# A change to a kernel

A Trainium2 kernel in raw Bass. Each change is traced through the code before it is run; then its result is given, and at the end why.

## The inputs

From the reference program:

~~~python
kernel_name = 'mk_gnn_resnorm_d4_gnn_r16_9bc49c'
~~~

The reference program's inputs, by name, type and shape:

~~~text
x: float32 [3125, 128]
src: int32 [50000]
dst: int32 [50000]
edge_attr_128: float32 [50000, 128]
edge_weight: float32 [50000]
L0_gnn_W1: float32 [128, 128]
L0_gnn_b1: float32 [128]
L0_gnn_W2: float32 [128, 128]
L0_gnn_b2: float32 [128]
L0_gnn_W3: float32 [128, 128]
L0_gnn_b3: float32 [128]
L1_gnn_weight_l: float32 [128, 128]
L1_gnn_weight_r: float32 [128, 128]
L1_gnn_att: float32 [1, 4, 32]
L1_gnn_bias: float32 [128]
L2_gnn_W_f: float32 [384, 128]
L2_gnn_b_f: float32 [128]
L2_gnn_W_s: float32 [384, 128]
L2_gnn_b_s: float32 [128]
L3_gnn_conv_W: float32 [10, 128, 128]
L3_gnn_conv_b: float32 [10, 128]
L3_gnn_ln_g: float32 [10, 128]
L3_gnn_ln_b: float32 [10, 128]
L3_gnn_res_W: float32 [128, 128]
L3_gnn_res_b: float32 [128]
L3_gnn_res_g: float32 [128]
L3_gnn_res_beta: float32 [128]
~~~

## The kernel

This version passes the check below. Parts that the changes do not touch are left out, as marked.

~~~python
import numpy as np
import concourse.bass as bass
from concourse import mybir
F32 = mybir.dt.float32
I32 = mybir.dt.int32
BF16 = mybir.dt.bfloat16
F32R = mybir.dt.float32r
ALU = mybir.AluOpType
ACT = mybir.ActivationFunctionType
AX = mybir.AxisListType
N = 3125
E = 50000
D = 128
T = 125
# ... lines 15 to 17 left out
EB = 512
PARTS = 3
# ... lines 20 to 34 left out
class Semaphores:
    def __init__(self, nc):
        self.nc, self.taken, self.c, self.stages = nc, [], {}, 0
    def take(self, name):
        self.taken.append(self.nc.alloc_semaphore(name))
        return self.taken[-1]
# ... lines 41 to 88 left out
def edge_lanes(nc, c, d, x_src, x_dst, x_w, x, columns):
    from contextlib import ExitStack
    with ExitStack() as ctx:
# ... lines 92 to 96 left out
        before = c["h_t"][0:ER, 2 * EC:3 * EC].bitcast(I32)
        step = c["h_t"][0:ER, 3 * EC:4 * EC + 1]
        ramp_i = c["h_t"][:, 2400:3040].bitcast(I32)
        spare = columns[:, 1, :, :].rearrange("p s c -> p (s c)")
# ... lines 101 to 132 left out
        earlier = c["dinv_b"][:, 2560:2688]
# ... lines 134 to 150 left out
         s_lt, s_tab, s_p, s_lx, s_xt, s_xc, s_q, s_k) = (c["sems"].take("lanes_" + n) for n in names)
        s_gl = [c["sems"].take(f"lanes_gathered_{k}") for k in range(GC)]
        s_fix = c["sems"].take("lanes_made_local")
# ... lines 154 to 361 left out
         s_af, s_ao, s_t6, s_mb, s_mk, s_d, s_v, s_in, s_rt, s_n, s_t, s_c, s_po, s_of) = (c["sems"].take("build_" + n) for n in names)
# ... lines 363 to 599 left out
        "sems": Semaphores(nc),
# ... lines 601 to 603 left out
        "pair_src": sb("pair_src", [128, KP], I32), "pair_dst": sb("pair_dst_local", [128, KP]),
# ... lines 605 to 614 left out
HEADS, HF = 4, 32
# ... lines 616 to 627 left out
PQ = 4
FILLERS = 6
KP = NU + NS - 1
KP += -KP % 32
NPB = KP // PQ
# ... lines 633 to 635 left out
class EdgePath:
# ... lines 637 to 646 left out
        self.after = sb("pairs_up_to_tile", [NS - 1, 1])
# ... lines 648 to 663 left out
            c["sems"].take("path_" + n) for n in names)
# ... lines 665 to 750 left out
    def vector(self, dve, n):
        c, ps, vec, breaks = self.c, self.ps, self.nc.vector, self.breaks
# ... lines 753 to 775 left out
        if n == 6:
# ... lines 777 to 779 left out
            vec.tensor_copy(c["pair_src"][:, :], ps[:, 0, 0:KP]).then_inc(self.s_dl, 1)
# ... lines 781 to 806 left out
class Layers:
    def __init__(self, nc, c, ctx, tag, weights, vectors, norm, ring=None):
        sb, _ = scope(nc, ctx)
# ... lines 810 to 814 left out
        self.rows = sb(tag + "_vector_rows", [self.nv * L, D])
# ... lines 816 to 821 left out
    def take_weights(self):
        self.s_w = self.c["sems"].take(self.tag + "_weights_loaded")
    def take(self):
        self.s_a = [self.c["sems"].take(f"{self.tag}_adjacency_loaded_{k}") for k in range(2)]
    def make_ring(self, nc, ctx):
        sb, _ = scope(nc, ctx)
        self.ring = sb(self.tag + "_adjacency", [128, 2, NS, BW])
        self.take()
        self.s_first = [self.c["sems"].take(f"{self.tag}_first_adjacency_loaded_{k}") for k in range(FIRST_PARTS)]
# ... lines 831 to 833 left out
    def load_layer(self, eng, l):
        eng.dma_start(self.w[:, l, :], self.weights[l]).then_inc(self.s_w, 16)
        for r, v in enumerate(self.vectors):
            eng.dma_start(self.rows[r * self.L + l:r * self.L + l + 1, :], v[l].unsqueeze(0)).then_inc(self.s_w, 16)
# ... lines 838 to 840 left out
    def begin_ring(self, eng, d):
        for k, sem in enumerate(self.s_first):
# ... lines 843 to 851 left out
class NormTail:
    def __init__(self, nc, c, ctx, tag, other, work):
        sb, _ = scope(nc, ctx)
# ... lines 855 to 858 left out
        (self.s_t, self.s_c, self.s_sq, self.s_vr, self.s_ln, self.s_dv, self.s_o, self.s_e) = (c["sems"].take(f"{tag}_{n}") for n in (
# ... lines 860 to 872 left out
    def scalar(self, act, j):
# ... lines 874 to 882 left out
        self.nc.scalar.activation(sq, self.variance[:, 0:n], ACT.Ln, bias=self.eps[:, 0:1]).then_inc(self.s_ln, 1)
        act.wait_ge(self.s_ln, j + 1)
        self.nc.scalar.activation(sq, sq, ACT.Exp, scale=-0.5).then_inc(self.s_dv, 1)
# ... lines 886 to 892 left out
class NormHead:
    def __init__(self, nc, c, tag):
        self.nc, self.c = nc, c
        (self.s_t, self.s_c, self.s_sq, self.s_vr, self.s_ln, self.s_dv, self.s_o) = (c["sems"].take(f"{tag}_{n}") for n in (
# ... lines 897 to 905 left out
    def tensor_variance(self, pe, j):
        n = SPANS[j][1]
        pe.wait_ge(self.s_sq, j + 1)
        if j >= 2:
            pe.wait_ge(self.s_ln, j - 1)
# ... lines 911 to 917 left out
    def scalar_deviation(self, act, j):
        sq = self.sq[j % 2][:, 0:SPANS[j][1]]
        act.wait_ge(self.s_vr, j + 1)
        self.nc.scalar.activation(sq, self.variance[j % 2][:, 0:SPANS[j][1]], ACT.Ln, bias=self.eps[:, 0:1]).then_inc(self.s_ln, 1)
        act.wait_ge(self.s_ln, j + 1)
        self.nc.scalar.activation(sq, sq, ACT.Exp, scale=-0.5).then_inc(self.s_dv, 1)
# ... lines 924 to 932 left out
class NodesNorm:
    def __init__(self, nc, c, ctx, other, out):
        sb, _ = scope(nc, ctx)
        self.nc, self.c, self.other, self.out = nc, c, other, out
        self.t = sb("norm_work", [128, 2, BW])
        self.rows = sb("out_nodes", [T, 2, WIDE, D])
# ... lines 939 to 941 left out
        self.scale = sb("out_deviation", [T, 2, WIDE])
        (self.s_t, self.s_tt, self.s_m, self.s_c, self.s_sq, self.s_v, self.s_ln, self.s_dv, self.s_o) = (c["sems"].take(f"out_{n}") for n in (
            "sum_ready", "tiles_turned", "features_summed", "tiles_centred", "squares_ready", "squares_summed", "log_ready", "deviation_ready", "tiles_scaled"))
        self.s_st = [c["sems"].take(f"out_stored_{k}") for k in range(2)]
# ... lines 946 to 959 left out
    def scalar(self, act, j):
        rows, _, k = self.tiles(j)
# ... lines 962 to 964 left out
        self.nc.scalar.activation(self.sq[:, 0:k, :], rows, ACT.Square).then_inc(self.s_sq, 1)
# ... lines 966 to 968 left out
        self.nc.scalar.activation(self.scale[:, j % 2, 0:k], self.spread[:, j % 2, 0:k], ACT.Ln, bias=self.eps[0:T, 0:1], scale=1.0 / D).then_inc(self.s_ln, 1)
        act.wait_ge(self.s_ln, j + 1)
        self.nc.scalar.activation(self.scale[:, j % 2, 0:k], self.scale[:, j % 2, 0:k], ACT.Exp, scale=-0.5).then_inc(self.s_dv, 1)
# ... lines 972 to 974 left out
    def vector(self, dve, j):
        rows, turned, k = self.tiles(j)
        vec = self.nc.vector
# ... lines 978 to 982 left out
        vec.scalar_tensor_tensor(rows, self.total[:, j % 2, 0:k].unsqueeze(2).to_broadcast([T, k, D]), -1.0 / D, turned, ALU.mult, ALU.add).then_inc(self.s_c, 1)
        dve.wait_ge(self.s_sq, j + 1)
        if j >= 2:
            dve.wait_ge(self.s_ln, j - 1)
        vec.tensor_reduce(self.spread[:, j % 2, 0:k], self.sq[:, 0:k, :], AX.X, ALU.add).then_inc(self.s_v, 1)
        dve.wait_ge(self.s_dv, j + 1)
        vec.tensor_tensor(rows, rows, self.scale[:, j % 2, 0:k].unsqueeze(2).to_broadcast([T, k, D]), ALU.mult).then_inc(self.s_o, 1)
    def store(self, sp, j):
        s0, k = READY[j][0], len(READY[j])
        sp.wait_ge(self.s_o, j + 1)
        for r in SPREAD:
            sp.dma_start(self.out[s0 * T:(s0 + k) * T, :].rearrange("(s r) f -> r s f", r=T)[r, :, :], self.rows[r, j % 2, 0:k, :]).then_inc(self.s_st[j % 2], 16)
# ... lines 995 to 997 left out
class TablesTail:
    def __init__(self, nc, c, d, ctx, norm, weights, rows, room, path):
        sb, _ = scope(nc, ctx)
        self.nc, self.c, self.norm, self.weights, self.rows, self.table = nc, c, norm, weights, rows, d["h_r"]
# ... lines 1002 to 1005 left out
        self.s_w, self.s_m, self.s_p, self.s_r, self.s_c = (c["sems"].take("gat_" + n) for n in (
            "weights_loaded", "tiles_multiplied", "parts_ready", "rest_ready", "sources_copied"))
        self.s_st = [c["sems"].take(f"gat_sources_stored_{k}") for k in range(2)]
# ... lines 1009 to 1023 left out
    def scalar(self, act, j):
        s0, n = READY[j][0], len(READY[j])
        act.wait_ge(self.s_m, 2 * j + 1)
        self.nc.scalar.copy(self.rows[:, 0, s0:s0 + n, :], self.target[:, 0:n, :]).then_inc(self.s_p, 1)
        for p in (1, 2):
            act.wait_ge(self.s_r, 2 * j + p)
            self.nc.scalar.copy(self.rows[:, p, s0:s0 + n, :], self.rest[:, 0:n, :]).then_inc(self.s_p, 1)
    def vector(self, dve, j):
# ... lines 1032 to 1037 left out
        self.nc.vector.tensor_tensor(self.rest[:, 0:n, :], self.target[:, 0:n, :], self.rows[:, 0, s0:s0 + n, :], ALU.subtract).then_inc(self.s_r, 1)
        dve.wait_ge(self.s_p, 3 * j + 2)
        self.nc.vector.tensor_tensor(self.rest[:, 0:n, :], self.rest[:, 0:n, :], self.rows[:, 1, s0:s0 + n, :], ALU.subtract).then_inc(self.s_r, 1)
# ... lines 1041 to 1048 left out
class Residual:
    FROM, EVERY = 8, 3
    def __init__(self, nc, c, ctx, l):
# ... lines 1052 to 1057 left out
        (self.s_y, self.s_sq, self.s_vr, self.s_ln, self.s_dv, self.s_nm, self.s_o, self.s_x) = (c["sems"].take("identity_" + n) for n in (
# ... lines 1059 to 1078 left out
    def scalar_squares(self, act, n):
        k = self.at(n + 1)
        if k is not None:
# ... lines 1082 to 1085 left out
            self.nc.scalar.activation(self.sq[:, 0:cols], self.ps[:, 0:cols], ACT.Square, bias=self.row[0]).then_inc(self.s_sq, 1)
    def scalar_deviation(self, act, n):
        k = self.at(n)
        if k is not None:
            sq = self.sq[:, 0:SPANS[k][1]]
            act.wait_ge(self.s_vr, k + 1)
            self.nc.scalar.activation(sq, self.variance[:, 0:SPANS[k][1]], ACT.Ln, bias=self.eps[:, 0:1]).then_inc(self.s_ln, 1)
            act.wait_ge(self.s_ln, k + 1)
            self.nc.scalar.activation(sq, sq, ACT.Exp, scale=-0.5).then_inc(self.s_dv, 1)
    def scalar_gelu(self, act, n):
        k = self.at(n)
        if k is not None:
            c0, cols = SPANS[k]
            act.wait_ge(self.s_nm, k + 1)
            self.nc.scalar.activation(self.sum[:, c0:c0 + cols], self.normed[:, 0:cols], ACT.Gelu, bias=self.row[2], scale=self.row[1]).then_inc(self.s_o, 1)
# ... lines 1101 to 1112 left out
def gcn_layers(nc, c, d, ly, tail, path=None, branch=None, nodes=None, tables=None, head=None):
# ... lines 1114 to 1116 left out
    with ExitStack() as ctx:
# ... lines 1118 to 1137 left out
        (s_hm, s_hs, s_bs, s_br, s_cs, s_vt, s_bm, s_vec, s_sq, s_vr, s_dv, s_nm, s_ln, s_out, s_e) = (
            c["sems"].take(f"{tag}_{n}") for n in names)
        s_mr, s_lo = c["sems"].take(f"{tag}_mean_weights_ready"), c["sems"].take(f"{tag}_squares_split")
# ... lines 1141 to 1177 left out
        def _(pe):
# ... lines 1179 to 1183 left out
            nc.tensor.transpose(vp[:, 0:nv * L], ly.rows[:, :], c["ident"][0:nv * L, 0:nv * L]).then_inc(s_vt, 1)
# ... lines 1185 to 1263 left out
        def _(act):
# ... lines 1265 to 1277 left out
            for n, (l, b, c0, cols) in enumerate(blocks):
                row = [vecs[:, r * L + l:r * L + l + 1] for r in range(nv)]
                yk = y[:, n % Y, 0:cols]
                if not norm:
                    act.wait_ge(s_br, n + 1)
                    nc.scalar.activation(c["h_t"][:, c0:c0 + cols], yk, ACT.Relu, bias=row[0]).then_inc(s_out, 1)
# ... lines 1284 to 1291 left out
                nc.scalar.activation(sq[:, 0:cols], yk, ACT.Square, bias=row[0]).then_inc(s_sq, 1)
# ... lines 1293 to 1297 left out
                nc.scalar.activation(sq[:, 0:cols], mp[:, 1, 0:cols], ACT.Ln, bias=eps[:, 0:1]).then_inc(s_ln, 1)
                act.wait_ge(s_ln, n + 1)
                nc.scalar.activation(sq[:, 0:cols], sq[:, 0:cols], ACT.Exp, scale=-0.5).then_inc(s_dv, 1)
                act.wait_ge(s_nm, n + 1)
                nc.scalar.activation(c["h_t"][:, c0:c0 + cols], yb[:, 0:cols], ACT.Gelu, bias=row[2], scale=row[1]).then_inc(s_out, 1)
# ... lines 1303 to 1307 left out
        def _(dve):
# ... lines 1309 to 1328 left out
            def scale(l, b):
# ... lines 1330 to 1393 left out
HOLD = BEHIND + 6
def attention(nc, c, d, att, rows, acc, meanwhile):
    from contextlib import ExitStack
    with ExitStack() as ctx:
        sb, pb = scope(nc, ctx)
        HW = HF + 1
# ... lines 1400 to 1408 left out
        xj = sb("source_rows", [128, HOLD, PQ, D])
# ... lines 1410 to 1412 left out
        oh = sb("att_node_onehot", [128, 4, PQ, T])
# ... lines 1414 to 1430 left out
        scale = sb("carried_scale", [T, HEADS])
        msg = sb("messages", [128, 2, PQ, HEADS, HW])
        p_z = pb("score_terms_psum", [128, 2, 512])
# ... lines 1434 to 1436 left out
        p_a = pb("pair_sum_psum", [128, 2, 512])
# ... lines 1438 to 1442 left out
        (s_in, s_ps, s_at, s_fs, s_fr, s_cl, s_oht, s_far, s_oh, s_z, s_lo, s_u, s_s, s_sc, s_T, s_up, s_lt, s_r, s_rc, s_rn, s_bd,
         s_fl, s_dp, s_c, s_cc, s_hf, s_tp, s_d, s_k, s_kk, s_sl, s_x, s_w, s_wc, s_msg, s_A, s_rs, s_O, s_hv) = (c["sems"].take("att_" + n) for n in names)
        s_g = [c["sems"].take(f"att_sources_gathered_{k}") for k in range(HOLD)]
        s_dr = [c["sems"].take(f"att_node_rows_loaded_{k}") for k in range(4)]
        s_bk = [c["sems"].take(f"att_breaks_loaded_{k}") for k in range(3)]
# ... lines 1448 to 1455 left out
        def _(pool):
            for b in range(NPB):
                if b >= HOLD:
                    pool.wait_ge(s_msg, b - HOLD + 1)
                for q in range(PQ):
                    pool.indirect_dma_start(xj[:, b % HOLD, q, :], None, d["h_r"],
                                            bass.IndirectOffsetOnAxis(ap=c["pair_src"][:, b * PQ + q:b * PQ + q + 1], axis=0)).then_inc(s_g[b % HOLD], 16)
            for b in range(NPB - HOLD, NPB):
                pool.wait_ge(s_g[b % HOLD], 16 * PQ * (b // HOLD + 1))
            for s0, n in GROUPS:
                pool.wait_ge(s_O, min(NU + s0 + n, KP))
# ... lines 1467 to 1491 left out
        def _(pe):
            def terms(b):
                tile = four(nc, pe, c["pair_tile"], b, NS - 1)
                pe.wait_ge(s_oht, b + 1)
                pe.wait_ge(s_g[b % HOLD], 16 * PQ * (b // HOLD + 1))
                if b >= 2:
                    pe.wait_ge(s_u, b - 1)
                for q in range(PQ):
                    o = p_z[:, b % 2, q * 128:(q + 1) * 128]
                    nc.tensor.matmul(o, xj[:, b % HOLD, q, :], c["ident"][:, :], start=True, stop=False, is_transpose=True)
                    for p in range(PARTS):
                        m = nc.tensor.matmul(o, rows[:, p, bass.ds(tile[q], 1), :].rearrange("r o f -> r (o f)"), oht[:, b % 2, q * 128:(q + 1) * 128],
                                             start=False, stop=p == PARTS - 1)
                m.then_inc(s_z, 1)
# ... lines 1506 to 1528 left out
            def weights(s):
# ... lines 1530 to 1533 left out
                if s >= 1:
                    pe.wait_ge(s_wc, PER_SB * s)
                    pe.wait_ge(s_msg, PER_SB * s)
                nc.tensor.transpose(p_w[:, 0:NL], wt[:, :], c["ident"][0:NL, 0:NL]).then_inc(s_w, 1)
            def keep_busy(b):
                s = b // PER_SB
                if s >= 2:
                    pe.wait_ge(s_sc, s - 1)
                for _ in range(FILLERS):
                    nc.tensor.matmul(p_s[:, s % 2, 128:512], rows[:, 0, 0, :], rows[:, 0, 0:3, :].rearrange("r s f -> r (s f)"), start=True, stop=True)
            def scatter(b):
                pe.wait_ge(s_msg, b + 1)
                pe.wait_ge(s_oh, b + 1)
                if b >= LATE:
                    pe.wait_ge(s_O, PQ * (b - 1))
                elif b >= 1:
                    pe.wait_ge(s_O, PQ * b)
                for q in range(PQ):
                    m = nc.tensor.matmul(sums(b)[0:T, q // 2, (q % 2) * SW:(q % 2 + 1) * SW], oh[:, b % 4, q, :],
                                         msg[:, b % 2, q, :, :].rearrange("p h f -> p (h f)"), start=True, stop=True)
                m.then_inc(s_A, 1)
# ... lines 1555 to 1557 left out
            for i in range(NPB + BEHIND + 1):
# ... lines 1559 to 1566 left out
                if 1 <= i < NPB:
                    keep_busy(i - 1)
                if 1 <= i <= NPB:
# ... lines 1570 to 1572 left out
                if i < NPB:
                    terms(i)
        @block.scalar
        def _(act):
            nc.scalar.preload_act_table_set(LOG_EXP)
            def copy_weights(b):
                act.wait_ge(s_w, b // PER_SB + 1)
                if b >= 1:
                    act.wait_ge(s_msg, b)
                if b >= 2:
                    act.wait_ge(s_A, b - 1)
                r = b % PER_SB * PQ
                nc.scalar.copy(msg[:, b % 2, :, :, HF:HW].rearrange("p q h o -> p q (h o)"), p_w[:, 0:NL].rearrange("p (h j) -> p j h", h=HEADS)[:, r:r + PQ, :]
                               ).then_inc(s_wc, 1)
            def onehots(b):
                if b >= 1:
                    act.wait_ge(s_oh, b)
                for q in range(PQ):
                    k = b * PQ + q
                    i = nc.scalar.activation(far[:, q, :], c["ramp"][:, 0:T], ACT.Abs, bias=c["pair_dst"][:, k:k + 1], scale=-1.0)
                i.then_inc(s_far, 1)
                act.wait_ge(s_far, b + 1)
                if b >= 4:
                    act.wait_ge(s_A, b - 3)
                nc.scalar.activation(oh[:, b % 4, :, :], far[:, :, :], ACT.Relu, bias=1.0, scale=-1.0).then_inc(s_oh, 1)
            def sloped(b):
                act.wait_ge(s_z, b + 1)
                if b >= 2:
                    act.wait_ge(s_u, b - 1)
                nc.scalar.activation(low[:, b % 2, :], p_z[:, b % 2, :], ACT.Copy, scale=SLOPE).then_inc(s_lo, 1)
# ... lines 1603 to 1614 left out
            def share(s):
# ... lines 1616 to 1618 left out
                nc.scalar.activation(keep[:, :], drop[:, :], ACT.Exp).then_inc(s_k, 1)
            def exponents(s):
# ... lines 1621 to 1623 left out
                nc.scalar.activation(wt[:, :], df[:, :], ACT.Exp).then_inc(s_x, 1)
            nc.scalar.activation(acc[:, :, :, :].rearrange("r w s f -> r (w s f)"), c["ramp"][0:T, 0:1].to_broadcast([T, 2 * NS * SW]), ACT.Copy, scale=0.0
                                 ).then_inc(s_cl, 1)
            act.wait_ge(s_ps, 1)
            for i in range(NPB + BEHIND):
# ... lines 1629 to 1634 left out
                if 1 <= i <= NPB:
# ... lines 1636 to 1638 left out
                if 0 <= i - BEHIND + AHEAD < NPB:
# ... lines 1640 to 1642 left out
            nc.scalar.activation(c["h_t"][:, :], c["ramp"][:, 0:1].to_broadcast([128, N]), ACT.Copy, scale=0.0)
        @block.vector
        def _(dve):
# ... lines 1646 to 1659 left out
            def onehots_t(b):
                dve.wait_ge(s_dr[b % 4], 16 * (b // 4 + 1))
                if b >= 2:
                    dve.wait_ge(s_z, b - 1)
                vec.tensor_scalar(oht[:, b % 2, :], dr[0:T, b % 4, :], c["lane"][0:T, 0:1], None, ALU.is_equal).then_inc(s_oht, 1)
            def leaky(b):
# ... lines 1666 to 1668 left out
                vec.tensor_tensor(u[:, b % 3, :], low[:, b % 2, :], p_z[:, b % 2, :], ALU.max).then_inc(s_u, 1)
# ... lines 1670 to 1707 left out
            def carried(s):
# ... lines 1709 to 1711 left out
                vec.scalar_tensor_tensor(scale[:, :], p_k, first[:, s:s + 1], others[:, s:s + 1].to_broadcast([T, HEADS]), ALU.mult, ALU.add).then_inc(s_sl, 1)
            def message(b):
                dve.wait_ge(s_wc, b + 1)
                r = b % PER_SB * PQ
                spread = p_w[:, 0:NL].rearrange("p (h j) -> p j h", h=HEADS)[:, r:r + PQ, :]
                vec.tensor_tensor(msg[:, b % 2, :, :, 0:HF], xj[:, b % HOLD, :, :].rearrange("p q (h f) -> p q h f", h=HEADS),
                                  spread.unsqueeze(3).to_broadcast([128, PQ, HEADS, HF]), ALU.mult).then_inc(s_msg, 1)
            def merge(b):
                tile = four(nc, dve, c["pair_tile"], b, NS - 1)
                s = b // PER_SB
                dve.wait_ge(s_A, b + 1)
                carries = b % PER_SB == 0 and b
                if carries:
                    dve.wait_ge(s_sl, s + 1)
                    dve.wait_ge(s_O, PQ * b)
                    for w in range(2):
                        heads = acc[:, w, bass.ds(tile[0], 1), :].rearrange("r o (h f) -> r (o h) f", h=HEADS)
                        vec.tensor_tensor(heads, heads, scale[:, :].unsqueeze(2).to_broadcast([T, HEADS, HW]), ALU.mult).then_inc(s_rs, 1)
                for q in range(PQ):
                    k = b * PQ + q
                    dve.wait_ge(s_O, k - 1) if k >= 2 else dve.wait_ge(s_cl, 1)
                    if carries and q < 2:
                        dve.wait_ge(s_rs, 2 * s)
                    o = acc[:, q % 2, bass.ds(tile[q], 1), :].rearrange("r o f -> r (o f)")
                    vec.tensor_tensor(o, o, sums(b)[0:T, q // 2, (q % 2) * SW:(q % 2 + 1) * SW], ALU.add).then_inc(s_O, 1)
            onehots_t(0)
            for i in range(NPB + BEHIND + 1):
                if BEHIND <= i < NPB + BEHIND:
                    message(i - BEHIND)
                if 1 <= i <= NPB:
# ... lines 1742 to 1744 left out
                if i + 1 < NPB:
# ... lines 1746 to 1750 left out
                if i > BEHIND:
                    merge(i - BEHIND - 1)
                if at(i, 2) is not None:
                    maxima(at(i, 2))
class Bridge:
    def __init__(self, nc, c, ctx):
        sb, _ = scope(nc, ctx)
        self.w = sb("gate_node_weights", [128, 2, 2 * D])
        self.bias = sb("gate_bias", [T, 2 * D])
        self.att_bias = sb("attention_bias", [128, 1])
        self.s_w, self.s_n = (c["sems"].take("bridge_" + n) for n in ("weights_loaded", "weights_negated"))
    def load(self, eng, nc, w_f, w_s, b_f, b_s, att_bias):
# ... lines 1763 to 1765 left out
        eng.dma_start(self.bias[:, 0:D], b_f.unsqueeze(0).to_broadcast([T, D])).then_inc(self.s_w, 16)
        eng.dma_start(self.bias[:, D:2 * D], b_s.unsqueeze(0).to_broadcast([T, D])).then_inc(self.s_w, 16)
# ... lines 1768 to 1770 left out
GROUPS = [(s, min(4, NS - s)) for s in range(0, NS, 4)]
def bridge_and_gate(nc, c, d, br, acc, rows, ea, w_f, w_s, ly, room):
    from contextlib import ExitStack
    with ExitStack() as ctx:
        sb, pb = scope(nc, ctx)
        HW, W, NG_ = HF + 1, 2 * D, len(GROUPS)
        near, wide = room
        out = near[0:T, 0:2 * 4 * W].rearrange("r (k s f) -> r k s f", k=2, s=4)
        y = near[0:T, 8 * W:8 * W + 8 * D].rearrange("r (k s f) -> r k s f", k=2, s=4)
        t = near[:, 8 * W + 8 * D:8 * W + 8 * D + 2 * CW].rearrange("f (k c) -> f k c", k=2)
        we = sb("edge_weights", [128, W])
        xj = near[:, 0:4 * PQ * W].rearrange("p (k q f) -> p k q f", k=4, q=PQ)
# ... lines 1783 to 1785 left out
        oh = sb("gate_node_onehot", [128, 4, PQ, T])
        oht = sb("gate_node_onehot_t", [T, 2, PQ * 128], BF16)
        z = wide[:, N:N + 2 * PQ * W].rearrange("p (k q f) -> p k q f", k=2, q=PQ)
        ab = sb("gate_core_abs", [128, PQ, W])
        sp_ = sb("gate_core_softplus", [128, PQ, W])
        msg = sb("gate_messages", [128, 2, PQ, D])
        odd = wide[:, 0:N]
        den = sb("weight_sum", [T, 2, 4, HEADS])
        inv = sb("weight_sum_inverse", [T, 2, 4, HEADS])
        sq = sb("norm1_squares", [128, 2, CW])
        eps = sb("norm1_eps", [128, 1])
# ... lines 1797 to 1802 stand in the diff
        p_src = [banks[0:T, k:k + 2, :].rearrange("r a (b f) -> r (a b) f", b=2) for k in (4, 6)]
        p_tgt = [p_src[1], p_src[0]]
        stage = [out[:, 0, :, :], out[:, 1, :, :], ab[0:T, :, :], sp_[0:T, :, :]]
        p_e, p_a = banks[:, 0, :], banks[:, 1, :]
        places = banks[:, 1, PQ * T:PQ * T + 3 * PQ]
# ... lines 1808 to 1815 stand in the diff
        (s_e, s_sg, s_si, s_y, s_tt, s_t, s_c, s_sq, s_vr, s_l1, s_dv, s_o, s_mt, s_ms, s_sc, s_p0, s_r, s_p1, s_p2) = (
            c["sems"].take("bridge_" + n) for n in names)
        s_st = [c["sems"].take(f"bridge_sources_stored_{k}") for k in range(4)]
        names = ("weights_loaded", "weights_negated", "sums_cleared", "onehot", "onehot_t", "edge_t", "edge_t_copied",
                 "core_sum", "core_sum_read", "core_abs", "core_exp", "log", "softplus", "gate", "messages", "pair_sums", "node_sums", "columns_summed",
                 "places_copied", "first_columns_summed")
        (s_w, s_wn, s_cl, s_oh, s_oht, s_eT, s_et, s_z, s_zr, s_ab, s_ex, s_ln, s_sp, s_gt, s_msg, s_A, s_O, s_fin, s_pl, s_fp) = (
# ... lines 1823 to 1832 stand in the diff
            for r in SPREAD:
                queue.dma_start(d["p_src"][s0 * T:(s0 + n) * T, :].rearrange("(s r) f -> r s f", r=T)[r, :, :], stage[g % 4][r, 0:n, :]).then_inc(s_st[g % 4], 16)
        @block.gpsimd
        def _(pool):
            pool.wait_ge(s_y, NG_)
            nc.gpsimd.memset(odd[:, :], 0.0).then_inc(s_cl, 1)
            for k in range(4):
                pool.wait_ge(s_st[k], 32 * len(range(k, NG_, 4)))
            for b in range(NPB):
                if b >= 4:
# ... lines 1843 to 1851 stand in the diff
                nc.gpsimd.tensor_tensor(c["h_t"][:, c0:c0 + n], c["h_t"][:, c0:c0 + n], odd[:, c0:c0 + n], ALU.add).then_inc(s_fp, 1)
            pool.wait_ge(s_fp, NSP - 1)
        @block.sync
        def _(sp):
            def edges(b):
# ... lines 1857 to 1864 left out
                for q in range(PQ):
                    sp.dma_start(e_n[:, k, q, :], ea[bass.ds(first[q], 128), :]).then_inc(s_ed[k], 16)
            sp.dma_start(we[:, 0:D], w_f[2 * D:3 * D, :]).then_inc(s_w, 16)
            sp.dma_start(we[:, D:W], w_s[2 * D:3 * D, :]).then_inc(s_w, 16)
# ... lines 1869 to 1872 left out
            for b in range(4, NPB):
# ... lines 1874 to 1877 left out
            for b in range(NPB - 4, NPB):
# ... lines 1879 to 1881 left out
        def _(pe):
# ... lines 1883 to 1920 left out
            def transposes(b):
# ... lines 1922 to 1924 left out
                for q in range(PQ):
                    m = nc.tensor.transpose(p_e[:, q * 128:(q + 1) * 128], e_n[:, b % 4, q, :], c["ident"][:, :])
                m.then_inc(s_eT, 1)
            def core(b):
# ... lines 1929 to 1935 left out
                if b >= CORES:
                    pe.wait_ge(s_msg, b - CORES + 1)
                for q in range(PQ):
                    o = p_z[:, b % CORES, q // 2, (q % 2) * W:(q % 2 + 1) * W]
                    nc.tensor.matmul(o, e_t[:, b % 2, q * 128:(q + 1) * 128], we[:, :], start=True, stop=False)
                    for p in range(PARTS):
# ... lines 1942 to 1958 stand in the diff
                    center(i)
                if there(i + 1):
                    turn(i + 1)
                if i == 2:
# ... lines 1963 to 1972 left out
            core(0)
            for b in range(NPB):
                if b + 2 < NPB:
                    transposes(b + 2)
# ... lines 1977 to 1988 stand in the diff
            def squares(g):
                cols = GROUPS[g][1] * T
                act.wait_ge(s_c, g + 1)
                if g >= 2:
                    act.wait_ge(s_o, g - 1)
                nc.scalar.activation(sq[:, g % 2, 0:cols], p_c[:, g % 2, 0:cols], ACT.Square).then_inc(s_sq, 1)
            def deviation(g):
                cols = GROUPS[g][1] * T
                act.wait_ge(s_vr, g + 1)
                nc.scalar.activation(sq[:, g % 2, 0:cols], p_v[:, 0:cols], ACT.Ln, bias=eps[:, 0:1]).then_inc(s_l1, 1)
                act.wait_ge(s_l1, g + 1)
                nc.scalar.activation(sq[:, g % 2, 0:cols], sq[:, g % 2, 0:cols], ACT.Exp, scale=-0.5).then_inc(s_dv, 1)
            def first_part(g):
                s0, n = GROUPS[g]
                act.wait_ge(s_mt, g + 1)
                nc.scalar.copy(rows[:, 0, s0:s0 + n, :], p_tgt[g % 2][:, 0:n, :]).then_inc(s_p0, 1)
            def second_part(g):
                s0, n = GROUPS[g]
                act.wait_ge(s_r, g + 1)
                nc.scalar.copy(rows[:, 1, s0:s0 + n, :], full[:, g % 3, 0:n, :]).then_inc(s_p1, 1)
            def copy_edges(b):
                act.wait_ge(s_eT, b + 1)
                if b >= 2:
# ... lines 2012 to 2019 stand in the diff
                    squares(i)
                if there(i - 3) and (i - 3) % 2:
                    store(act, i - 3)
                if there(i):
                    deviation(i)
            for g in range(NG_ + 1):
                if there(g):
                    first_part(g)
                if there(g - 1):
                    second_part(g - 1)
# ... lines 2030 to 2048 stand in the diff
            vec.memset(eps[:, :], EPS).then_inc(s_e, 1)
            def normed(g):
                s0, n = GROUPS[g]
                a = acc[:, 0, s0:s0 + n, :].rearrange("r s (h f) -> r s h f", h=HEADS)
# ... lines 2053 to 2071 left out
            def biased(g):
# ... lines 2073 to 2076 left out
                vec.tensor_tensor(stage[g % 4][:, 0:n, :], p_src[g % 2][:, 0:n, :], br.bias[:, :].unsqueeze(1).to_broadcast([T, n, W]), ALU.add).then_inc(s_sc, 1)
            def rest(g):
# ... lines 2079 to 2082 left out
                vec.tensor_tensor(full[:, g % 3, 0:n, :], p_tgt[g % 2][:, 0:n, :], rows[:, 0, s0:s0 + n, :], ALU.subtract).then_inc(s_r, 1)
            def third_part(g):
                s0, n = GROUPS[g]
                dve.wait_ge(s_p1, g + 1)
                vec.tensor_tensor(rows[:, 2, s0:s0 + n, :], full[:, g % 3, 0:n, :], rows[:, 1, s0:s0 + n, :], ALU.subtract).then_inc(s_p2, 1)
            def copy_places(b):
                n = min(3, NPB - b) * PQ
                if b:
                    dve.wait_ge(s_oh, b)
                vec.tensor_copy(places[:, 0:n], c["pair_dst"][:, b * PQ:b * PQ + n]).then_inc(s_pl, 1)
            def onehots(b):
                dve.wait_ge(s_dr[b % 4], 16 * (b // 4 + 1))
                if b >= 2:
                    dve.wait_ge(s_z, b - 1)
                vec.tensor_scalar(oht[:, b % 2, :], dr[0:T, b % 4, :], c["lane"][0:T, 0:1], None, ALU.is_equal).then_inc(s_oht, 1)
                if b >= 4:
                    dve.wait_ge(s_A, b - 3)
                dve.wait_ge(s_pl, b // 3 + 1)
# ... lines 2101 to 2131 stand in the diff
                vec.tensor_tensor(c["h_t"][:, c0:c0 + n], c["h_t"][:, c0:c0 + n], odd[:, c0:c0 + n], ALU.add).then_inc(s_fin, 1)
                dve.wait_ge(s_fin, 1)
            normed(0)
            normed(1)
            for i in range(NG_ + 3):
# ... lines 2137 to 2140 left out
                if i == 0:
                    dve.wait_ge(br.s_w, br.LOADS)
                    vec.tensor_scalar(br.w[:, :, 0:D], br.w[:, :, 0:D], -1.0, None, ALU.mult).then_inc(br.s_n, 1)
                    vec.tensor_scalar(br.bias[:, 0:D], br.bias[:, 0:D], -1.0, None, ALU.mult).then_inc(br.s_n, 1)
# ... lines 2145 to 2156 left out
                    onehots(i - 7)
            for g in range(NG_ + 1):
                if there(g):
                    rest(g)
                if there(g - 1):
# ... lines 2162 to 2168 stand in the diff
                if b % 3 == 1 and b + 2 < NPB:
                    copy_places(b + 2)
                if b + 2 < NPB:
                    onehots(b + 2)
                if b >= 1:
# ... lines 2174 to 2183 stand in the diff
    c = shared_tensors(nc)
    c["sems"].begin(c)
    d = dram_scratch(nc)
    c["adj_stored"] = [c["sems"].take(f"adjacency_columns_stored_{k}") for k in range(2)]
    c["dinv_loaded"], c["dinv_stored"] = c["sems"].take("dinv_loaded"), c["sems"].take("dinv_stored")
# ... lines 2189 to 2193 left out
    near = middle.enter_context(nc.sbuf_tensor("near_room", [128, PARTS * NS * D // 2], F32))
    rows = near[0:T, :].bitcast(BF16).rearrange("r (p s f) -> r p s f", p=PARTS, s=NS)
    with ExitStack() as held:
        sb, _ = scope(nc, held)
# ... lines 2198 to 2215 left out
        gcn_layers(nc, c, d, ly, norm, path=path, tables=TablesTail(nc, c, d, held, norm, (a["L1_gnn_weight_l"], a["L1_gnn_weight_r"]), rows, near, path))
    c["sems"].end()
    wf, ws = a["L2_gnn_W_f"], a["L2_gnn_W_s"]
    with middle:
        sb, _ = scope(nc, middle)
# ... lines 2221 to 2223 left out
        attention(nc, c, d, a["L1_gnn_att"], rows, acc,
# ... lines 2225 to 2228 left out
    c["sems"].end()
# ... lines 2230 to 2236 left out
def kernel(**inputs):
# ... lines 2238 to 2243 left out
    for name in _INS:
        a = _np.ascontiguousarray(inputs[name])
        if name == 'edge_attr_128':
            rows = _np.zeros((E + EB, D), a.dtype)
            rows[:E] = a
            a = rows
# ... lines 2250 to 2255 left out
~~~

## The check

Each version is built for the chip and then run in the instruction-level simulator with its race detector on. The run must end, and the outputs must be finite and agree with the reference within bounds. A version can fail by a data race, a semaphore race, a deadlock, NaN or inf, wrong values, a read of memory that it has not written, or a refusal by the build. The simulator fills memory that was never written with NaN and refuses most reads of bytes that still belong to an earlier tile.

## Change 1, to the kernel above

~~~diff
--- before.py
+++ after.py
@@ -1797,6 +1797,7 @@
         full = sb("gate_target_full", [T, 3, 4, W])
         banks = pb("gate_banks", [128, 8, 512])
         CORES = 3
+        ENDING = NPB - 1
         p_t = banks[:, 0, :].rearrange("f (k r) -> f k r", k=4)
         p_v = banks[:, 1, :]
         p_c = banks[:, 2:4, :]
@@ -1808,8 +1809,12 @@
         p_z = banks[:, 2:8, :].rearrange("p (k a) c -> p k a c", k=CORES)
         def core_of(b):
             return p_z[:, b % CORES, :, :].rearrange("p a (b f) -> p (a b) f", b=2)
-        def gate_of(b):
+        def gate_of(b, q0, q1):
+            if b == ENDING:
+                return p_z[:, b % CORES, q0 // 2, 0:(q1 - q0) * D].rearrange("p (q f) -> p q f", f=D)
             return p_z[:, b % CORES, 0, :].rearrange("p (q f) -> p q f", q=PQ)
+        def sum_of(b, q):
+            return (p_e if b == ENDING and q >= PQ // 2 else p_a)[:, q * T:(q + 1) * T]
         names = ("eps_ready", "sums_guarded", "sums_inverse", "tiles_normed", "tiles_turned", "sum_ready", "centred", "squares_ready", "variance_ready",
                  "log_ready", "deviation_ready", "out", "targets_multiplied", "sources_multiplied", "sources_biased", "first_part", "rest", "second_part",
                  "third_part")
@@ -1823,10 +1828,13 @@
             c["sems"].take("gate_" + n) for n in names)
         s_g = [c["sems"].take(f"gate_sources_gathered_{k}") for k in range(4)]
         s_ed = [c["sems"].take(f"gate_edges_loaded_{k}") for k in range(4)]
+        s_gf = c["sems"].take("gate_first_half_gathered")
         s_dr = [c["sems"].take(f"gate_node_rows_loaded_{k}") for k in range(4)]
         block = ctx.enter_context(nc.Block(no_gpsimd_drain=True))
         def there(g):
             return 0 <= g < NG_
+        def parts(b):
+            return ((0, PQ // 2), (PQ // 2, PQ)) if b == ENDING else ((0, PQ),)
         def store(queue, g):
             s0, n = GROUPS[g]
             queue.wait_ge(s_sc, g + 1)
@@ -1843,9 +1851,11 @@
                     pool.wait_ge(s_zr, b - 3)
                 for q in range(PQ):
                     pool.indirect_dma_start(xj[:, b % 4, q, :], None, d["p_src"],
-                                            bass.IndirectOffsetOnAxis(ap=c["pair_src"][:, b * PQ + q:b * PQ + q + 1], axis=0)).then_inc(s_g[b % 4], 16)
-            for b in range(NPB - 4, NPB):
+                                            bass.IndirectOffsetOnAxis(ap=c["pair_src"][:, b * PQ + q:b * PQ + q + 1], axis=0)).then_inc(s_gf if b == ENDING and q < PQ // 2 else s_g[b % 4], 16)
+            for b in range(NPB - 4, ENDING):
                 pool.wait_ge(s_g[b % 4], 16 * PQ * (b // 4 + 1))
+            pool.wait_ge(s_gf, 16 * PQ // 2)
+            pool.wait_ge(s_g[ENDING % 4], 16 * (PQ * (ENDING // 4) + PQ // 2))
             for j in range(NSP - 1):
                 c0, n = SPANS[j]
                 pool.wait_ge(s_O, PQ * (DONE[j] + 1))
@@ -1942,17 +1952,18 @@
                         m = nc.tensor.matmul(o, oht[:, b % 2, q * 128:(q + 1) * 128], rows[:, p, bass.ds(tile[q], 1), :].rearrange("r o f -> r (o f)"),
                                              start=False, stop=p == PARTS - 1)
                 m.then_inc(s_z, 1)
-            def keep_busy(n):
+            def keep_busy(n, spare):
                 pe.wait_ge(s_et, NPB)
                 for _ in range(n):
-                    nc.tensor.matmul(p_e[:, :], rows[:, 0, 0, 0:128], rows[:, 0, 1:3, :].rearrange("r s f -> r (s f)"), start=True, stop=True)
+                    nc.tensor.matmul(spare, rows[:, 0, 0, 0:128], rows[:, 0, 1:3, :].rearrange("r s f -> r (s f)"), start=True, stop=True)
             def scatter(b):
-                pe.wait_ge(s_msg, b + 1)
-                if b >= 1:
-                    pe.wait_ge(s_O, PQ * b)
-                for q in range(PQ):
-                    m = nc.tensor.matmul(p_a[:, q * T:(q + 1) * T], msg[:, b % 2, q, :], oh[:, b % 4, q, :], start=True, stop=True)
-                m.then_inc(s_A, 1)
+                for k, (q0, q1) in enumerate(parts(b)):
+                    pe.wait_ge(s_msg, b + k + 1)
+                    if b >= 1 and k == 0:
+                        pe.wait_ge(s_O, PQ * b)
+                    for q in range(q0, q1):
+                        m = nc.tensor.matmul(sum_of(b, q), msg[:, b % 2, q, :], oh[:, b % 4, q, :], start=True, stop=True)
+                    m.then_inc(s_A, 1)
             turn(0)
             for i in range(NG_ + 2):
                 if there(i):
@@ -1977,12 +1988,12 @@
                 if b + 1 < NPB:
                     core(b + 1)
                 else:
-                    keep_busy(16)
+                    keep_busy(16, p_e[:, :])
                 if b >= 1:
                     scatter(b - 1)
-            keep_busy(8)
+            keep_busy(8, p_e[:, :])
             scatter(NPB - 1)
-            keep_busy(6)
+            keep_busy(6, p_z[:, (ENDING + 1) % CORES, 0, :])
         @block.scalar
         def _(act):
             nc.scalar.preload_act_table_set(LOG_EXP)
@@ -2012,8 +2023,9 @@
                     act.wait_ge(s_z, b - 1)
                 nc.scalar.copy(e_t[:, b % 2, :], p_e[:, :]).then_inc(s_et, 1)
             def gate(b):
-                act.wait_ge(s_sp, b + 1)
-                nc.scalar.activation(gate_of(b), sp_[:, :, 0:D], ACT.Exp, scale=-1.0).then_inc(s_gt, 1)
+                for k, (q0, q1) in enumerate(parts(b)):
+                    act.wait_ge(s_sp, b + k + 1)
+                    nc.scalar.activation(gate_of(b, q0, q1), sp_[:, q0:q1, 0:D], ACT.Exp, scale=-1.0).then_inc(s_gt, 1)
             act.wait_ge(s_e, 1)
             for i in range(NG_ + 3):
                 if there(i):
@@ -2030,19 +2042,20 @@
                 if g in (3, 4):
                     copy_edges(g - 3)
             for b in range(NPB):
-                act.wait_ge(s_zr, b + 1)
-                if b >= 1:
-                    act.wait_ge(s_ln, b)
-                nc.scalar.activation(ab[:, :, :], z[:, b % 2, :, :], ACT.Abs).then_inc(s_ab, 1)
-                if b + 2 < NPB:
-                    copy_edges(b + 2)
-                if b >= 1:
-                    gate(b - 1)
-                act.wait_ge(s_ab, b + 1)
-                nc.scalar.activation(ab[:, :, :], ab[:, :, :], ACT.Exp, scale=-1.0).then_inc(s_ex, 1)
-                act.wait_ge(s_ex, b + 1)
-                nc.scalar.activation(core_of(b), ab[:, :, :], ACT.Ln, bias=1.0).then_inc(s_ln, 1)
-            gate(NPB - 1)
+                for k, (q0, q1) in enumerate(parts(b)):
+                    act.wait_ge(s_zr, b + k + 1)
+                    if b >= 1 and k == 0:
+                        act.wait_ge(s_ln, b)
+                    nc.scalar.activation(ab[:, q0:q1, :], z[:, b % 2, q0:q1, :], ACT.Abs).then_inc(s_ab, 1)
+                    if b + 2 < NPB:
+                        copy_edges(b + 2)
+                    if b >= 1 and b + k != ENDING:
+                        gate(ENDING - 1 if k else b - 1)
+                    act.wait_ge(s_ab, b + k + 1)
+                    nc.scalar.activation(ab[:, q0:q1, :], ab[:, q0:q1, :], ACT.Exp, scale=-1.0).then_inc(s_ex, 1)
+                    act.wait_ge(s_ex, b + k + 1)
+                    nc.scalar.activation(core_of(b)[:, q0:q1, :], ab[:, q0:q1, :], ACT.Ln, bias=1.0).then_inc(s_ln, 1)
+            gate(ENDING)
         @block.vector
         def _(dve):
             vec = nc.vector
@@ -2101,31 +2114,43 @@
                 place = places[:, b % 3 * PQ:(b % 3 + 1) * PQ]
                 vec.tensor_tensor(oh[:, b % 4, :, :], c["ramp"][:, 0:T].unsqueeze(1).to_broadcast([128, PQ, T]),
                                   place.unsqueeze(2).to_broadcast([128, PQ, T]), ALU.is_equal).then_inc(s_oh, 1)
-            def add(b):
-                dve.wait_ge(s_z, b + 1)
-                dve.wait_ge(s_g[b % 4], 16 * PQ * (b // 4 + 1))
-                if b >= 2:
+            def add(b, k=0):
+                q0, q1 = parts(b)[k]
+                if k == 0:
+                    dve.wait_ge(s_z, b + 1)
+                if b < ENDING:
+                    dve.wait_ge(s_g[b % 4], 16 * PQ * (b // 4 + 1))
+                elif k == 0:
+                    dve.wait_ge(s_gf, 16 * PQ // 2)
+                else:
+                    dve.wait_ge(s_g[b % 4], 16 * (PQ * (b // 4) + PQ // 2))
+                if b >= 2 and k == 0:
                     dve.wait_ge(s_sp, b - 1)
-                vec.tensor_tensor(z[:, b % 2, :, :], core_of(b), xj[:, b % 4, :, :], ALU.add).then_inc(s_zr, 1)
-            def softplus(b):
-                dve.wait_ge(s_ln, b + 1)
-                if b >= 1:
+                vec.tensor_tensor(z[:, b % 2, q0:q1, :], core_of(b)[:, q0:q1, :], xj[:, b % 4, q0:q1, :], ALU.add).then_inc(s_zr, 1)
+            def softplus(b, k=0):
+                q0, q1 = parts(b)[k]
+                dve.wait_ge(s_ln, b + k + 1)
+                if b >= 1 and k == 0:
                     dve.wait_ge(s_msg, b)
-                vec.scalar_tensor_tensor(sp_[:, :, :], z[:, b % 2, :, :], 0.0, core_of(b), ALU.max, ALU.add).then_inc(s_sp, 1)
-            def message(b):
-                dve.wait_ge(s_gt, b + 1)
-                dve.wait_ge(s_oh, b + 1)
-                if b >= 2:
-                    dve.wait_ge(s_A, b - 1)
-                vec.tensor_tensor(msg[:, b % 2, :, :], gate_of(b), sp_[:, :, D:W], ALU.mult).then_inc(s_msg, 1)
+                vec.scalar_tensor_tensor(sp_[:, q0:q1, :], z[:, b % 2, q0:q1, :], 0.0, core_of(b)[:, q0:q1, :], ALU.max, ALU.add).then_inc(s_sp, 1)
+            def message(b, k=0):
+                q0, q1 = parts(b)[k]
+                dve.wait_ge(s_gt, b + k + 1)
+                if k == 0:
+                    dve.wait_ge(s_oh, b + 1)
+                    if b >= 2:
+                        dve.wait_ge(s_A, b - 1)
+                vec.tensor_tensor(msg[:, b % 2, q0:q1, :], gate_of(b, q0, q1), sp_[:, q0:q1, D:W], ALU.mult).then_inc(s_msg, 1)
             def merge(b):
                 node = four(nc, dve, c["pair_node"], b, N - T)
-                dve.wait_ge(s_A, b + 1)
+                starts = {q0: k for k, (q0, _) in enumerate(parts(b))}
                 for q in range(PQ):
+                    if q in starts:
+                        dve.wait_ge(s_A, b + starts[q] + 1)
                     k = b * PQ + q
                     dve.wait_ge(s_O, k - 1) if k >= 2 else dve.wait_ge(s_cl, 1)
                     o = (odd if q % 2 else c["h_t"])[:, bass.ds(node[q], T)]
-                    vec.tensor_tensor(o, o, p_a[:, q * T:(q + 1) * T], ALU.add).then_inc(s_O, 1)
+                    vec.tensor_tensor(o, o, sum_of(b, q), ALU.add).then_inc(s_O, 1)
             def fold_last():
                 c0, n = SPANS[NSP - 1]
                 dve.wait_ge(s_O, PQ * (DONE[NSP - 1] + 1))
@@ -2162,7 +2187,7 @@
                     third_part(g - 1)
             add(0)
             for b in range(NPB):
-                if b >= 1:
+                if 1 <= b < ENDING:
                     softplus(b - 1)
                 if b >= 2:
                     merge(b - 2)
@@ -2174,10 +2199,15 @@
                     message(b - 1)
                 if b + 1 < NPB:
                     add(b + 1)
-            softplus(NPB - 1)
-            merge(NPB - 2)
-            message(NPB - 1)
-            merge(NPB - 1)
+                if b + 1 == ENDING:
+                    softplus(b)
+                    add(ENDING, 1)
+            softplus(ENDING, 0)
+            softplus(ENDING, 1)
+            merge(ENDING - 1)
+            message(ENDING, 0)
+            message(ENDING, 1)
+            merge(ENDING)
             fold_last()
 def graph_network(nc, a, out):
     from contextlib import ExitStack
~~~

### Trace

1. The hunks in diff order.
   - `ENDING = NPB - 1` is a new constant.
   - `gate_of(b, q0, q1)` puts the last batch's gate in one half of each bank of its core slot. `sum_of(b, q)` sends q 2, 3 of the last batch to `p_e` (bank 0) instead of `p_a` (bank 1).
   - `s_gf` is a new semaphore, and `parts(b)` yields (0,2),(2,4) for ENDING.
   - Pool: the last batch's q 0, 1 gathers increment `s_gf`, and the final waits are split.
   - PE: `keep_busy(n, spare)`; `scatter` runs per part; the last six fillers move to `p_z[:, (ENDING + 1) % CORES, 0, :]`.
   - Scalar: `gate`, Abs, Exp and Ln run per part, and `gate(ENDING - 1)` moves.
   - Vector: `add`, `softplus`, `message` and `merge` run per part.

   Below, E stands for ENDING.

2. Shapes. `p_z` covers banks 2 to 7, two banks per slot. `core_of(b)[:, 0:2, :]` is the slot's first bank (2 × 256 fp32) and `[:, 2:4, :]` its second. `gate_of(E, 0, 2)` is `p_z[:, E % 3, 0, 0:256]` and `gate_of(E, 2, 4)` is `p_z[:, E % 3, 1, 0:256]`. Both rearrange to [128, 2, 128], matching `sp_[:, q0:q1, 0:D]` and `msg[:, b % 2, q0:q1, :]`. `sum_of(E, 2)` is columns 250:375 of bank 0 and q = 3 is 375:500, inside the bank. Only ScalarE, VectorE and TensorE touch these, all in fp32. The message has one PSUM input and one SBUF input, which the Trainium skill permits (at most one PSUM tensor input). The operands are legal.

3. Gather counts. Earlier batches on slot E % 4 number E // 4, each adding 64. Batch E adds 32 to `s_gf` and 32 to `s_g[E % 4]`. `add(E, 0)` waits for `s_gf` 32, the full sum of both DMAs. `add(E, 1)` waits for 16·(4·(E // 4) + 2), again the full total. Can batch E's increments meet the wait of `add(E - 4)`? Pool first does `pool.wait_ge(s_zr, b - 3)`, so `add(E - 4)` has finished. The final pool loop stops at E − 1, and the two explicit waits cover E. `xj[:, E % 4, 0:2]` and `2:4` are disjoint and each is read under its own wait. Closed.

4. Scalar, by hand. Trip E−1 has one part: it waits `s_zr` E, runs Abs, makes no `copy_edges` call since E + 1 < NPB is false, runs `gate(E - 2)`, then Exp and Ln, taking `s_ln` to E. Trip E, k = 0: waits `s_zr` E+1 and `s_ln` E, runs Abs on q 0, 1, skips the gate because b + k equals ENDING, then Exp and Ln, `s_ln` E+1. Trip E, k = 1: waits `s_zr` E+2, runs Abs on q 2, 3, then `gate(E - 1)` waiting `s_sp` E, then Exp and Ln, `s_ln` E+2. Then `gate(E)` waits `s_sp` E+1 and E+2. Every gate runs exactly once. The upper half of `ab` is overwritten at k = 1 after `s_ln` E, so Ln of E−1 has finished with it. The in-place Exp and the Ln each wait on their own count.

5. Vector, by hand.
   - Trip E−1: `softplus(E - 2)`, `merge(E - 3)`, `message(E - 2)`, `add(E)`, `softplus(E - 1)`, `add(E, 1)`.
   - Trip E: `merge(E - 2)`, `message(E - 1)`.
   - Tail: `softplus(E, 0)`, `softplus(E, 1)`, `merge(E - 1)`, `message(E, 0)`, `message(E, 1)`, `merge(E)`.

   Each softplus and message appears once: `1 <= b < ENDING` stops at `softplus(E - 2)`, and E−1 is issued in the new branch.

6. Is there a cycle? `add(E)` needs `s_z` E+1. `core(E)` on PE precedes `scatter(E - 2)`, and its slot wait is `s_msg` E−2, given by `message(E - 3)` in vector trip E−2. `softplus(E - 1)` needs Ln of E−1, which needs `gate(E - 2)`, which needs `softplus(E - 2)` at the head of trip E−1; nothing in that chain needs `add(E)`. `message(E - 1)` needs `s_gt` E, from `gate(E - 1)`, which sits behind `s_zr` E+2; `add(E, 1)` was issued earlier. `softplus(E, 1)` needs only scalar work that precedes `gate(E)`. `merge(E - 1)` needs `scatter(E - 1)`, which waits `s_msg` E and `s_O` 4·(E−1), supplied by `message(E - 1)` and `merge(E - 2)`. `message(E, 0)` needs `gate(E)` part 0, behind `s_sp` E+1. No cycle in the printed lines.

7. Reuse of `sp_` and `z`. `softplus(E, 0)` waits `s_msg` E, so `message(E - 1)` and, through `s_gt`, `gate(E - 1)` have read all of `sp_`. The k = 1 call has no such wait of its own, but follows the one already met on the same queue. `add(E, 0)` waits `s_sp` E−1, so `softplus(E - 2)` has left `z[:, E % 2]`; the Abs that read it is earlier in the chain. `add(E, 1)` inherits that wait and the `s_z` one. `softplus(E - 1)`, after `add(E)`, reads the other `z` half. The `msg` slot is free under `s_A` E−1, waited at k = 0 before either half is written. Same-engine data (`softplus` to `message`) passes through `s_sp` and `s_gt`, so no result is read without a semaphore.

8. Do ScalarE and VectorE meet in a PSUM bank? The Trainium skill says that two engines on one bank and quadrant collide even at disjoint columns. Ln part 0 writes the slot's first bank while `add(E, 1)` may read the second. Ln part 1 writes the second only after `s_zr` E+2, while `softplus(E, 0)` may read the first. `gate(E)` part 0 writes the first after `s_sp` E+1, while `softplus(E, 1)` may read the second. `gate` part 1 writes the second after `s_sp` E+2, while `message(E, 0)` may read the first. This is why the gate of ENDING is split by bank; the old one-bank layout would have put part 1 into the first bank. Separate banks each time.

9. PE and VectorE on banks 0 and 1. `scatter(E)` part 0 waits `s_msg` E+1 and `s_O` 4·E, so `merge(E - 1)` has left `p_a`. Part 1 writes `p_e` after `s_msg` E+2; `merge(E)` may be reading `p_a` in the other bank. `merge(E)` waits `s_A` E+1 at q = 0 and E+2 at q = 2; the later `k = b * PQ + q` does not disturb `starts`, a dictionary. Could `places` in bank 1 meet a scatter? The last `onehots` is in trip E−2, ahead of `message(E - 3)`, while `merge(E - 4)` has already seen its scatter end.

10. Fillers. The first 16 and the 8 write `p_e` after `s_et` NPB, so `copy_edges` is done with it. The skill says TensorE writes land in issue order, hence `scatter(E)` part 1 overwrites the filler data; each of its matmuls has `start=True`, so nothing accumulates. The final 6 write the first bank of slot (E+1) % 3, which is that of E−2. Its last reader is `message(E - 2)`, and PE has already waited `s_msg` E+2. Had they stayed in `p_e`, they would have hit `merge(E)`; they do not.

11. Remaining places. The extra increments on `s_zr`, `s_ln`, `s_sp`, `s_gt`, `s_msg` and `s_A` come only with batch E; printed waits from earlier batches are at most E, and those for E count its parts separately. `s_O` keeps its total, so `fold_last` and the pool folds are unchanged. The sums go to `h_t` and `odd` in the same q order. `Semaphores` resets are left out; one more `take` sits with the others of this stage.

12. The riskiest access is the second half of the last scatter in `p_e`; it is closed by `s_et` NPB before, `s_A` E+2 for its reader, and the move of the last fillers to an idle core bank. No fault was found in the printed lines, so the forecast is a pass.

Verdict before the run: it passes the check (chance of passing: 92 in 100).

### Result

The version passed the check. It also gave the right result on a Trainium2 chip.

## Why change 1 passed

A near version failed with a data race:

~~~text
PsumBankConflict: PSUM bank conflict (core 0): DVE READ(gate_banks) and the earlier Activation WRITE(gate_banks) both use PSUM bank 4, partitions 0-31, and nothing orders them: the earlier instruction is Activation instruction #1958 and engine DVE is only synchronized with Activation instructions through #1957.
Prior Instruction I-46948 : ACT Activation wait:S[gate_softplus]>=105 out=[dt.float32@gate_banks_set+2304:[[4096, 128], [1, 256]]] in=[dt.float32@gate_core_softplus_set+512:[[1024, 128], [256, 2], [1, 128]], 0, -1, 0] func=ActivationFunctionType.Exp  update:S[gate_gate]++1
[cut]
~~~

From that version to this one (the hunks that bear on the fault; 2 others are left out):

~~~diff
--- before.py
+++ after.py
@@ -1809,6 +1810,10 @@
         def core_of(b):
             return p_z[:, b % CORES, :, :].rearrange("p a (b f) -> p (a b) f", b=2)
-        def gate_of(b):
+        def gate_of(b, q0, q1):
+            if b == ENDING:
+                return p_z[:, b % CORES, q0 // 2, 0:(q1 - q0) * D].rearrange("p (q f) -> p q f", f=D)
             return p_z[:, b % CORES, 0, :].rearrange("p (q f) -> p q f", q=PQ)
+        def sum_of(b, q):
+            return (p_e if b == ENDING and q >= PQ // 2 else p_a)[:, q * T:(q + 1) * T]
         names = ("eps_ready", "sums_guarded", "sums_inverse", "tiles_normed", "tiles_turned", "sum_ready", "centred", "squares_ready", "variance_ready",
                  "log_ready", "deviation_ready", "out", "targets_multiplied", "sources_multiplied", "sources_biased", "first_part", "rest", "second_part",
@@ -1949,8 +1953,8 @@
                                              start=False, stop=p == PARTS - 1)
                 m.then_inc(s_z, 1)
-            def keep_busy(n):
+            def keep_busy(n, spare):
                 pe.wait_ge(s_et, NPB)
                 for _ in range(n):
-                    nc.tensor.matmul(p_e[:, :], rows[:, 0, 0, 0:128], rows[:, 0, 1:3, :].rearrange("r s f -> r (s f)"), start=True, stop=True)
+                    nc.tensor.matmul(spare, rows[:, 0, 0, 0:128], rows[:, 0, 1:3, :].rearrange("r s f -> r (s f)"), start=True, stop=True)
             def scatter(b):
                 for k, (q0, q1) in enumerate(parts(b)):
@@ -1959,5 +1963,5 @@
                         pe.wait_ge(s_O, PQ * b)
                     for q in range(q0, q1):
-                        m = nc.tensor.matmul(p_a[:, q * T:(q + 1) * T], msg[:, b % 2, q, :], oh[:, b % 4, q, :], start=True, stop=True)
+                        m = nc.tensor.matmul(sum_of(b, q), msg[:, b % 2, q, :], oh[:, b % 4, q, :], start=True, stop=True)
                     m.then_inc(s_A, 1)
             turn(0)
@@ -1985,10 +1989,10 @@
                     core(b + 1)
                 else:
-                    keep_busy(16)
+                    keep_busy(16, p_e[:, :])
                 if b >= 1:
                     scatter(b - 1)
-            keep_busy(8)
+            keep_busy(8, p_e[:, :])
             scatter(NPB - 1)
-            keep_busy(6)
+            keep_busy(6, p_z[:, (ENDING + 1) % CORES, 0, :])
         @block.scalar
         def _(act):
@@ -2022,5 +2026,5 @@
                 for k, (q0, q1) in enumerate(parts(b)):
                     act.wait_ge(s_sp, b + k + 1)
-                    nc.scalar.activation(gate_of(b)[:, q0:q1, :], sp_[:, q0:q1, 0:D], ACT.Exp, scale=-1.0).then_inc(s_gt, 1)
+                    nc.scalar.activation(gate_of(b, q0, q1), sp_[:, q0:q1, 0:D], ACT.Exp, scale=-1.0).then_inc(s_gt, 1)
             act.wait_ge(s_e, 1)
             for i in range(NG_ + 3):
@@ -2137,5 +2141,5 @@
                     if b >= 2:
                         dve.wait_ge(s_A, b - 1)
-                vec.tensor_tensor(msg[:, b % 2, q0:q1, :], gate_of(b)[:, q0:q1, :], sp_[:, q0:q1, D:W], ALU.mult).then_inc(s_msg, 1)
+                vec.tensor_tensor(msg[:, b % 2, q0:q1, :], gate_of(b, q0, q1), sp_[:, q0:q1, D:W], ALU.mult).then_inc(s_msg, 1)
             def merge(b):
                 node = four(nc, dve, c["pair_node"], b, N - T)
@@ -2147,5 +2151,5 @@
                     dve.wait_ge(s_O, k - 1) if k >= 2 else dve.wait_ge(s_cl, 1)
                     o = (odd if q % 2 else c["h_t"])[:, bass.ds(node[q], T)]
-                    vec.tensor_tensor(o, o, p_a[:, q * T:(q + 1) * T], ALU.add).then_inc(s_O, 1)
+                    vec.tensor_tensor(o, o, sum_of(b, q), ALU.add).then_inc(s_O, 1)
             def fold_last():
                 c0, n = SPANS[NSP - 1]
~~~

The last batch runs its gate in two parts. ScalarE can write part 1 while VectorE's `message(E, 0)` reads part 0 (E is `ENDING`). On `s_gt`, `message(E, 0)` waits only for E+1, and its other waits do not cover part 1, so nothing orders it against part 1.

The line that keeps it right is `return p_z[:, b % CORES, q0 // 2, 0:(q1 - q0) * D]`, which gives each part its own bank.

The near version kept `gate_of(b)[:, q0:q1, :]`, with both parts in one bank. Its message fits: `wait:S[gate_softplus]>=105` is E + 2, so E = 103. Slot 103 % 3 = 1 holds banks 4 and 5, and offset 2304 = 4·512 + 256 is the upper half of bank 4, so the write is gate part 1. VectorE was synchronized through #1957, likely part 0. The reader is likely `message(E, 0)`; the printed part does not identify that instruction.

The deciding rule is in the message and in the Trainium skill's PSUM page: two engines on one bank and quadrant collide, even at disjoint columns.

The near version also had `merge(E)` reading `p_a` while part 1 of the scatter could write it. `sum_of` moves that part to `p_e`, and the last fillers leave `p_e` for an idle core bank. No printed message shows those pairs (not run).

The trace in hindsight. The forecast was right. Step 8 decided it: it names the collision at disjoint columns and states that the one-bank layout would put part 1 into the first bank, which is the near version's failure. The recounts hold: with E = 103, slot 3 of the gathers has 103 // 4 = 25 earlier batches, and the last fillers use slot 104 % 3 = 2, that of batch 101. The pass settles, for the simulator, the absence of a cycle (step 6) and the orders in steps 7, 9 and 10; the chip run separately gave the right result. Step 11 rested partly on the left-out reset code of `Semaphores`.

To carry over. When work on one PSUM tile is split so that one engine writes a part while another reads the other, check that the parts lie in different banks, including results and fillers placed in reused banks; disjoint columns are not enough.
